# Scan layer and attention layer, each followed by a mixture of experts

A Trainium2 kernel in Tile, and a series of changes to it. Each change is traced through the code, then its result is given.

The kernel runs B = 8 batches of T = 512 tokens through a scan layer and then an attention layer, each followed by two shared experts and sixteen routed ones. Activations are normalized by the vector engine, turned so that channels lie on partitions by tensor engine transposes into PSUM (`turned`), and multiplied there with weights held in SBUF. The work of several batches is written as generators, and `beside` always steps the one whose finished fraction is smallest, so a place such as 0.28 is issued before 0.29. Tiles come from tagged pools, among them `kb4` with KB = 9 slots and `col` with COLS = 6. Tracked reads and writes of those tiles order the engines and the DMAs.

## The inputs

The reference program's inputs, by name, type and shape:

~~~text
L0_attn_a_x: float32 [8, 512, 256]
L0_attn_a_Win: float32 [256, 512]
L0_attn_a_bin_: float32 [512]
L0_attn_a_Bp: float32 [512, 16]
L0_attn_a_Cp: float32 [16, 512]
L0_attn_a_Dp: float32 [512]
L0_attn_a_Wout: float32 [512, 256]
L0_attn_a_bout: float32 [256]
L0_attn_b_Wqkv: float32 [768, 256]
L0_attn_b_Wout: float32 [256, 256]
L0_ffn_router_w: float32 [16, 256]
L0_ffn_bias: float32 [16]
L0_ffn_gate_w: float32 [16, 256, 256]
L0_ffn_up_w: float32 [16, 256, 256]
L0_ffn_down_w: float32 [16, 256, 256]
L0_ffn_sh_gate_w: float32 [256, 512]
L0_ffn_sh_up_w: float32 [256, 512]
L0_ffn_sh_down_w: float32 [512, 256]
~~~

## The kernel

This version passes the check below. Parts that the changes do not touch are left out, as marked.

~~~python
from contextlib import ExitStack, nullcontext
import numpy as np
import concourse.bass as bass
import concourse.tile as tile
from concourse import mybir
from concourse.masks import make_identity
from concourse._compat import with_exitstack
FP = mybir.dt.float32
AF = mybir.ActivationFunctionType
ALU = mybir.AluOpType
AX = mybir.AxisListType
P = 128
SQ = 32
QUAD = P // SQ
B, T, D = 8, 512, 256
NT = T // P
KD = D // P
DI, DS = 512, 16
NI = DI // P
DECAY = 0.9
H, DK = 16, 16
HG = 4
NO = H * DK // P
VC = DK + 1
E, F = 16, 256
NSH = 2
KF = F // P
EG, TKG, TK = 4, 2, 4
EPG = E // EG
ROUTE_SCALE = 2.5
NTOK = B * T
BLK = P
NBLK = (TK * NTOK - E) // BLK + E
REG = NTOK + BLK
LIKELY = TK * NTOK // BLK + E // 2
NROW = E * REG + BLK
SAME = 4
ROW = D + 2 * TK + SAME
HALF = ROW + D
NJ = NTOK // BLK
DONE = [min(E * (b + 1) * NT, NBLK) for b in range(B)]
CAND = NJ * E // P
WEXP = 2 * KD * F + KF * D
I32 = mybir.dt.int32
U32 = mybir.dt.uint32
EPS = 1e-5
CLIP = 10.0
KB, COLS = 9, 6
HALVED = 1597463007.0
PACE = 2
SENT = 4
HELD = 6
AHEAD = 6
BY_PE = 3
SUMMED = {0: DONE[0], 1: 76, 2: 88, 3: 110, 4: 127}
PICKS = 5
ES, QK = 6, 6
ATT_SCALE = 0.25
TOP, LOW = float(np.exp(CLIP)), float(np.exp(-CLIP))
BANKS = [((0,), 4 * P), ((3, 1), 4 * P), ((2,), 2 * P)]
# ... lines 61 to 83 left out
):
    nc = tc.nc
    const = ctx.enter_context(tc.tile_pool(name="const", bufs=1))
    xpool = ctx.enter_context(tc.tile_pool(name="xpool", bufs=3))
    work = ctx.enter_context(tc.tile_pool(name="work", bufs=2))
    small = ctx.enter_context(tc.tile_pool(name="small", bufs=2))
    stage, instead = {}, {}
    def bank(shape, name: str, kind: str = "one"):
        kind = instead.get(kind, kind)
        return stage[kind].tile(shape, FP, tag=kind, name=name)
    def banks_of(**many):
        pools = ExitStack()
        for kind, bufs in many.items():
            stage[kind] = pools.enter_context(
                tc.tile_pool(name=f"ps_{kind}", bufs=bufs, space=bass.MemoryType.PSUM)
            )
        return pools
    dram = ctx.enter_context(tc.tile_pool(name="dram", bufs=1, space=bass.MemoryType.DRAM))
    xg = [dram.tile([NROW, ROW], FP, name=f"xg_{i}") for i in range(2)]
    parts = [[dram.tile([NTOK + BLK, D], FP, name=f"part_{i}_{j}") for j in range(2)] for i in range(2)]
    x_tiles = {}
    def values(name: str):
        return work.tile([P, NT * (H * VC + 32 - VC)], FP, tag="v", name=name)
    def load_x(b: int):
        x_sb = xpool.tile([P, NT, D], FP, tag="x", name=f"x_{b}")
        x_tiles[b] = x_sb
        src = x_in[b].rearrange("(t p) d -> p t d", p=P)
        if b == 0:
            for t in range(NT):
                (nc.scalar if t % 2 else nc.sync).dma_start(out=x_sb[:, t, :], in_=src[:, t, :])
            return None
        return nc.sync.dma_start(out=x_sb, in_=src)
    def rows_of(part, b: int):
        return part[b * T : (b + 1) * T, :].rearrange("(t p) d -> p t d", p=P)
    def load_sum(i: int, b: int, more, queue=nc.sync):
        x_sb = xpool.tile([P, NT, D], FP, tag="x", name=f"x{i}_{b}")
# ... lines 120 to 129 left out
    ident = const.tile([P, P], FP, name="ident")
    make_identity(nc, ident)
    w_scan = const.tile([P, 2 * KD * DI], FP, tag="w_sa", name="w_scan")
    w_in_sb = w_scan[:, 0 : KD * DI].rearrange("p (k i) -> p k i", k=KD)
    nc.scalar.dma_start(out=w_in_sb, in_=w_in.rearrange("(k p) i -> p k i", p=P))
    b_in_sb = const.tile([P, NI], FP, name="b_in_sb")
    nc.gpsimd.dma_start(out=b_in_sb, in_=b_in.rearrange("(c p) -> p c", p=P))
    d_sb = const.tile([P, NI], FP, name="d_sb")
    nc.gpsimd.dma_start(out=d_sb, in_=d_skip.rearrange("(c p) -> p c", p=P))
    bc_parts = work.tile([P, 3, NI, DS], FP, tag="col", name="bc_parts", bufs=COLS)
    bp_sb, cp_sb, bc_all = (bc_parts[:, n] for n in range(3))
    nc.gpsimd.dma_start(out=bp_sb, in_=b_proj.rearrange("(c p) j -> p c j", p=P))
    nc.gpsimd.dma_start(out=cp_sb, in_=c_proj_t.rearrange("(c p) j -> p c j", p=P))
    w_out_sb = w_scan[:, KD * DI :].rearrange("p (c d) -> p c d", c=NI)
    nc.scalar.dma_start(out=w_out_sb, in_=w_out.rearrange("(c p) d -> p c d", p=P))
    b_out_sb = const.tile([P, D], FP, name="b_out_sb")
    nc.gpsimd.dma_start(out=b_out_sb, in_=b_out.partition_broadcast(P))
    load_x(1)
    rw_sb = const.tile([P, KD, SQ], FP, name="rw_sb")
    nc.gpsimd.memset(rw_sb, 0.0)
    nc.gpsimd.dma_start(out=rw_sb[:, :, 0:E], in_=router_t.rearrange("(k p) e -> p k e", p=P))
    rb_sb = const.tile([P, E], FP, name="rb_sb")
    nc.gpsimd.dma_start(out=rb_sb, in_=route_bias.partition_broadcast(P))
    pending = []
    def by_vector(op, *args):
        pending.append(lambda: tc.keep_in_program_order(op(*args)))
    sg_sb = const.tile([P, KD, NSH * F], FP, name="sg_sb")
    su_sb = const.tile([P, KD, NSH * F], FP, name="su_sb")
    sd_sb = const.tile([P, NSH * KF, D], FP, name="sd_sb")
    def load_shared():
        nc.sync.dma_start(out=sg_sb, in_=sh_gate_w.rearrange("(k p) f -> p k f", p=P))
        nc.sync.dma_start(out=su_sb, in_=sh_up_w.rearrange("(k p) f -> p k f", p=P))
        nc.sync.dma_start(out=sd_sb, in_=sh_down_w.rearrange("(k p) d -> p k d", p=P))
    shared = [
        (None, sg_sb[:, :, s * F : (s + 1) * F], su_sb[:, :, s * F : (s + 1) * F], sd_sb[:, s * KF : (s + 1) * KF, :])
        for s in range(NSH)
    ]
    w_all = const.tile([P, E * WEXP], FP, name="w_all")
    def load_expert(e: int):
        at = e * WEXP
        gu = w_all[:, at : at + 2 * KD * F].rearrange("p (s k f) -> p s k f", k=KD, s=2)
        nc.sync.dma_start(out=gu[:, 0], in_=gate_w[e].rearrange("(p k) f -> p k f", p=P))
        nc.sync.dma_start(out=gu[:, 1], in_=up_w[e].rearrange("(p k) f -> p k f", p=P))
        nc.sync.dma_start(
            out=w_all[:, at + 2 * KD * F : at + WEXP].rearrange("p (k d) -> p k d", k=KF),
            in_=down_w[e].rearrange("(k p) d -> p k d", p=P),
        )
    before = const.tile([P, EG, EG], FP, name="before")
# ... lines 178 to 187 left out
    neg_half = const.tile([P, NT], FP, name="neg_half")
    nc.gpsimd.memset(neg_half, -0.5)
    decay = const.tile([P, 1], FP, name="decay")
    nc.vector.memset(decay, DECAY)
    begun = const.tile([P, 1], FP, name="begun")
    nc.scalar.activation(begun, decay, AF.Sigmoid)
    by_vector(nc.vector.tensor_mul, bc_all, bp_sb, cp_sb)
    bc_sb = const.tile([P, NI], FP, name="bc_sb")
    by_vector(nc.vector.tensor_reduce, bc_sb, bc_all, AX.X, ALU.add)
    def load_attention_weights():
        w_att = const.tile([P, KD * 4 * D], FP, tag="w_sa", name="w_att")
        wqkv_sb = w_att[:, 0 : KD * 3 * D].rearrange("p (k e) -> p k e", k=KD)
        nc.sync.dma_start(out=wqkv_sb, in_=wqkv_t.rearrange("(k p) e -> p k e", p=P))
        wo_sb = w_att[:, KD * 3 * D :].rearrange("p (k d) -> p k d", k=KD)
        nc.sync.dma_start(out=wo_sb, in_=wo_t.rearrange("(k p) d -> p k d", p=P))
        return wqkv_sb, wo_sb
    parity = const.tile([P, 2], FP, name="parity")
    by_vector(
        nc.vector.tensor_reduce, parity, ident.rearrange("p (q w c) -> p w q c", q=HG, w=2), AX.XY, ALU.add
    )
    causal = const.tile([P, 2, P], FP, name="causal")
    nc.gpsimd.memset(causal, TOP)
    nc.gpsimd.affine_select(
        out=causal, in_=causal, compare_op=ALU.is_ge, fill=0.0, base=0, pattern=[[0, 2], [1, P]], channel_multiplier=-1
    )
    tri = const.tile([P, P], FP, name="tri")
    nc.gpsimd.memset(tri, 1.0)
    nc.gpsimd.affine_select(
        out=tri, in_=tri, compare_op=ALU.is_gt, fill=0.0, base=0, pattern=[[1, P]], channel_multiplier=-1
    )
    ones = const.tile([P, P], FP, name="ones")
    nc.gpsimd.memset(ones, 1.0)
    numbers = const.tile([P, E], FP, name="numbers")
    nc.gpsimd.iota(numbers, [[1, E]], base=0, channel_multiplier=0, allow_small_or_imprecise_dtypes=True)
    region = const.tile([P, E], FP, name="region")
    for e in range(E):
        nc.gpsimd.memset(region[:, e : e + 1], float(e * REG))
    steps = const.tile([P, NJ], FP, name="steps")
    nc.gpsimd.iota(steps, [[BLK, NJ]], base=0, channel_multiplier=0, allow_small_or_imprecise_dtypes=True)
    number = const.tile([P, NBLK], FP, name="number")
    nc.gpsimd.iota(number, [[1, NBLK]], base=0, channel_multiplier=0, allow_small_or_imprecise_dtypes=True)
    mine = const.tile([P, E], FP, name="mine")
    by_vector(nc.vector.tensor_reduce, mine, ident.rearrange("p (g e) -> p e g", e=E), AX.X, ALU.add)
    groups = const.tile([P, P // E], FP, name="groups")
    by_vector(nc.vector.tensor_reduce, groups, ident.rearrange("p (g e) -> p g e", e=E), AX.X, ALU.add)
    cand_e = const.tile([P, 1], FP, name="cand_e")
    spelled = const.tile([P, E], FP, name="spelled")
    by_vector(nc.vector.tensor_mul, spelled, mine, numbers)
    by_vector(nc.vector.tensor_reduce, cand_e, spelled, AX.X, ALU.add)
    cand_j = const.tile([P, CAND], FP, name="cand_j")
# ... lines 238 to 241 left out
    below = const.tile([P, E], FP, name="below")
    by_vector(nc.vector.tensor_scalar, below, numbers, cand_e, None, ALU.is_lt)
    cand_at = const.tile([P, 2, CAND], FP, name="cand_at")
# ... lines 245 to 250 left out
    zeros = const.tile([P, ROW], FP, name="zeros")
# ... lines 252 to 265 left out
        def steps():
            for piece in pieces:
                yield from piece.steps
        return Piece(sum(piece.columns for piece in pieces), steps())
    def beside(*pieces):
        def steps():
            done = dict.fromkeys(range(len(pieces)), 0)
            while done:
                k = min(done, key=lambda k: done[k] / pieces[k].columns)
                step = next(pieces[k].steps, None)
                if step is None:
                    del done[k]
                else:
                    done[k] += step
                    yield step
        return Piece(sum(piece.columns for piece in pieces), steps())
    def timed(steps, *places):
        def scaled():
            now = 0
            for place in places:
                yield place - now
                now = place
                next(steps)
            for _ in steps:
                pass
        return Piece(1, scaled())
    def spread(first: float, last: float, many: int):
        return [first + (last - first) * k / many for k in range(many)]
    def some(steps, many: int):
        for _ in range(many):
            yield next(steps)
    def issue(piece):
        for _ in piece.steps:
            pass
    wide = []
    def turned(src, tag: str, into, copies, home=None, past=None):
        rows = src()
        if home is None:
            dst = work.tile([P, KD, T], FP, tag="kb4", name=f"xT_{tag}", bufs=KB)
        else:
            dst = home(f"xT_{tag}")
        into(dst)
        for k in range(KD):
            pt = bank([P, NT, P], f"pt_{tag}_{k}")
            for t in range(NT):
                with tc.issue_after(past[-1].ins) if past else nullcontext():
                    nc.tensor.transpose(pt[:, t, :], rows[:, t, k * P : (k + 1) * P], ident)
            flat = pt.rearrange("p t q -> p (t q)")
            copies[k](dst[:, k, :], flat)
            yield T // 2
    by_both = (nc.scalar.copy, nc.vector.tensor_copy)
    by_scalar = (nc.scalar.copy, nc.scalar.copy)
    def normed(b: int, tag: str, place, by_vector: bool = False, pinned: bool = False, past=lambda: None):
        keep = tc.keep_in_program_order if pinned else lambda made: made
        x_sb = x_tiles[b]
        stats = small.tile([P, NT, 6], FP, tag="stats", name=f"stats_{tag}")
        mv = small.tile([P, NT, 2], FP, tag="mv", name=f"mv_{tag}")
        for t in range(NT):
            keep(nc.vector.bn_stats(stats[:, t, :], x_sb[:, t, :]))
            keep(nc.vector.bn_aggr(mv[:, t, :], stats[:, t, :]))
            yield
        rstd = small.tile([P, NT], FP, tag="rstd", name=f"rstd_{tag}")
        if by_vector:
            var = small.tile([P, NT], FP, tag="var", name=f"var_{tag}", bufs=1)
            keep(nc.vector.tensor_scalar(var, mv[:, :, 1], EPS, None, ALU.add))
            bits = small.tile([P, NT], I32, tag="bits", name=f"bits_{tag}", bufs=1)
            keep(nc.vector.tensor_scalar(bits, var.bitcast(I32), 1, None, ALU.logical_shift_right))
            keep(nc.vector.tensor_scalar(rstd.bitcast(I32), bits, -1.0, HALVED, ALU.mult, ALU.add))
            off = small.tile([P, NT], FP, tag="off", name=f"off_{tag}", bufs=1)
            for _ in range(3):
                keep(nc.vector.tensor_mul(off, rstd, rstd))
                keep(nc.vector.scalar_tensor_tensor(off, off, -0.5, var, ALU.mult, ALU.mult))
                keep(nc.vector.scalar_tensor_tensor(rstd, off, 1.5, rstd, ALU.add, ALU.mult))
            yield
        else:
            nc.vector.tensor_scalar(rstd, mv[:, :, 1], EPS, None, ALU.add)
            nc.gpsimd.tensor_tensor(rstd, rstd, neg_half, ALU.pow)
        xn = place()
        for t in range(NT):
            with tc.issue_after(past().ins) if past() is not None else nullcontext():
                keep(
                    nc.vector.tensor_scalar(
                        xn[:, t, :], x_sb[:, t, :], mv[:, t, 0:1], rstd[:, t : t + 1], ALU.subtract, ALU.mult
                    )
                )
            yield
    def kb4(name: str):
        return work.tile([P, NT, D], FP, tag="kb4", name=name, bufs=KB)
    def add_projection(b: int, lhs_of, w_sb, n: int, tag: str):
        x_sb = x_tiles[b]
        for half in range(2):
            py = bank([P, 2, D], f"py_{tag}_{half}")
            for j in range(2):
                t = 2 * half + j
                for c in range(n):
                    nc.tensor.matmul(
                        py[:, j, :],
                        lhsT=lhs_of(c)[:, t * P : (t + 1) * P],
# ... lines 364 to 367 left out
                yield n * D
            rows = x_sb[:, 2 * half : 2 * half + 2, :]
            nc.vector.tensor_add(rows, py, rows)
    class Scan:
        mixture, ahead, copies = 0, 1, by_scalar
        early = 0
        norms, scores, choose = (0.08, 0.2, 0.32, 0.4), (0.48, 0.52, 0.61, 0.66), (0.71, 0.97)
        last_rows, last_scores = (0.26, 0.33), (0.43, 0.46)
        def load(self, b: int):
            if b + 1 < B and b > 0:
                with tc.issue_after(load_x(b + 1).ins):
                    for load in later[b - 1 :: shares]:
                        load()
        def end(self):
            pass
        def project(self, b: int, xnT):
            def steps():
                x_sb = x_tiles[b]
                for t in range(NT):
                    nc.gpsimd.tensor_add(x_sb[:, t, :], x_sb[:, t, :], b_out_sb)
                    yield 1
            return xnT, Piece(NT, steps())
        def main(self, b: int, xnT):
            tag = f"s{b}"
            def steps():
                y_sb = []
                for c in range(NI):
                    pz = bank([P, T], f"pz_{tag}_{c}")
                    for k in range(KD):
                        nc.tensor.matmul(
                            pz,
                            lhsT=w_in_sb[:, k, c * P : (c + 1) * P],
                            rhs=xnT[:, k, :],
                            start=(k == 0),
                            stop=(k == KD - 1),
                        )
                    bias = b_in_sb[:, c : c + 1]
                    xi = work.tile([P, T], FP, tag="col", name=f"xi_{tag}_{c}", bufs=COLS)
                    nc.scalar.activation(xi, pz, AF.Sigmoid, bias=bias)
                    nc.vector.scalar_tensor_tensor(xi, pz, bias, xi, ALU.add, ALU.mult)
                    state = work.tile([P, T], FP, tag="col", name=f"state_{tag}_{c}", bufs=COLS)
                    nc.vector.tensor_tensor_scan(state, decay.to_broadcast([P, T]), xi, 0.0, ALU.mult, ALU.add)
                    nc.scalar.mul(xi, xi, d_sb[:, c : c + 1])
                    if c % 2 == 0:
                        y_sb.append(work.tile([P, 2, T], FP, tag="kb4", name=f"y_{tag}_{c}", bufs=KB))
                    nc.vector.scalar_tensor_tensor(
                        y_sb[-1][:, c % 2, :], state, bc_sb[:, c : c + 1], xi, ALU.mult, ALU.add
                    )
                    yield KD * T
                yield NI * T
                yield from add_projection(b, lambda c: y_sb[c // 2][:, c % 2, :], w_out_sb, NI, tag)
            return Piece((KD + 1) * NI * T + NT * NI * D, steps())
    def kept(values, rows: int, n: int, most: int, tag: str):
        sel = small.tile([P, rows, n], FP, tag=f"sel{n}", name=f"sel_{tag}")
        step = min(rows, T // (n * n))
        for r in range(0, rows, step):
# ... lines 424 to 427 left out
            gt = work.tile([P, step, n, n], FP, tag="col", name=f"gt_{tag}_{r}", bufs=COLS)
            eq = work.tile([P, step, n, n], FP, tag="col", name=f"eq_{tag}_{r}", bufs=COLS)
# ... lines 430 to 439 left out
    class Route:
        def __init__(self, i: int, b: int, copies):
            self.i, self.b, self.tag, self.copies = i, b, f"m{i}_{b}", copies
            self.held = {}
            self.rest = choices(i, b, self.tag, self.held, b < B - 1)
        def place(self):
            rows = work.tile([P, NT, ROW], FP, tag="rows", name=f"sorted_{self.tag}")
            tc.keep_in_program_order(
                nc.gpsimd.iota(
                    rows[:, :, D + 2 * TK :].bitcast(I32), [[P, NT], [0, SAME]], base=self.b * T, channel_multiplier=1
                )
            )
            self.held["rows"] = rows
            return rows[:, :, 0:D]
        def norm(self, by_vector: bool = False):
            past = (lambda: gained.get(self.b - 1)) if self.i == 0 else lambda: None
            return normed(self.b, self.tag, self.place, by_vector, past=past)
        def scores(self):
            yield from turned(
                lambda: self.held["rows"][:, :, 0:D],
                self.tag,
                lambda xnT: self.held.update(xnT=xnT),
                self.copies,
                past=wide if self.i == 0 and self.b == B - 2 else None,
            )
            yield from logits(self.i, self.b, self.tag, self.held)
    def logits(i: int, b: int, tag: str, held):
        xnT = held["xnT"]
        pl = bank([P, NT, SQ], f"pl_{tag}")
        for k in range(KD):
            for j in range(QUAD):
                nc.tensor.matmul(
                    pl[j * SQ : (j + 1) * SQ, :, :],
                    lhsT=rw_sb[:, k, :],
                    rhs=xnT[:, k, :].rearrange("p (t j s) -> p j t s", j=QUAD, s=SQ)[:, j],
                    start=(k == 0),
                    stop=(k == KD - 1),
                    tile_position=(0, j * SQ),
                )
        for _ in range(NT):
            yield
        turned_pl = work.tile([P, NT, SQ], FP, tag="col", name=f"logit_{tag}", bufs=COLS)
        nc.vector.transpose(turned_pl, pl)
        pl = turned_pl[:, :, 0:E]
        score = small.tile([P, NT, E], FP, tag="score", name=f"score_{tag}")
        if i == 0:
            nc.scalar.activation(score, pl, AF.Sigmoid)
        else:
            nc.scalar.activation(score, pl, AF.Exp, scale=-1.0)
            nc.vector.tensor_scalar(score, score, 3.0e38, 1.0, ALU.min, ALU.add)
            nc.vector.reciprocal(score, score)
        held["score"] = score
    def choices(i: int, b: int, tag: str, held, paced: bool):
        rows, score = held["rows"], held["score"]
        s = small.tile([P, NT, E], FP, tag="s", name=f"s_{tag}")
        nc.vector.tensor_add(s, score, rb_sb.unsqueeze(1).to_broadcast([P, NT, E]))
        s4 = s.rearrange("p t (g i) -> p (t g) i", i=EPG)
        hi = small.tile([P, NT * EG, 2], FP, tag="hi", name=f"hi_{tag}")
        lo = small.tile([P, NT * EG, 2], FP, tag="lo", name=f"lo_{tag}")
        nc.vector.tensor_tensor(hi, s4[:, :, 0:2], s4[:, :, 2:4], ALU.max)
        nc.vector.tensor_tensor(lo, s4[:, :, 0:2], s4[:, :, 2:4], ALU.min)
        top = small.tile([P, NT * EG, 3], FP, tag="top", name=f"top_{tag}")
# ... lines 502 to 505 left out
        group = small.tile([P, NT, EG], FP, tag="group", name=f"group_{tag}")
# ... lines 507 to 513 left out
        best = small.tile([P, NT, 8], FP, tag="best", name=f"best_{tag}")
        which = small.tile([P, NT, 8], U32, tag="which", name=f"which_{tag}")
# ... lines 516 to 523 left out
        pick = work.tile(shape, FP, tag="col", name=f"pick_{tag}", bufs=COLS)
# ... lines 525 to 531 left out
        sel = small.tile([P, NT, E], FP, tag="sel", name=f"sel_{tag}")
# ... lines 533 to 539 left out
        row = small.tile([P, NT + 1, E], FP, tag="row", name=f"row_{tag}", bufs=3)
# ... lines 541 to 544 left out
        if i == 1 and b in SUMMED:
            upto[b] = small.tile([1, E], FP, tag=f"upto_{b}", name=f"upto_{b}", bufs=1)
            nc.vector.tensor_copy(upto[b], row[0:1, NT, :])
        where = small.tile([P, NT, E], FP, tag="where", name=f"where_{tag}", bufs=1)
        nc.vector.tensor_add(where, pr[:, 0], row[:, 0:NT, :])
        yield
        def of_choices(values, tag: str):
            found = work.tile(shape, FP, tag="col", name=f"found_{tag}", bufs=COLS)
# ... lines 553 to 557 left out
            got = small.tile([P, NT, TK], FP, tag="choices", name=f"choices_{tag}")
            nc.vector.tensor_reduce(got, found, AX.X, ALU.add)
            return got
        slots = small.tile([P, NT * TK], U32, tag="slots", name=f"slots_{tag}")
# ... lines 562 to 566 left out
        den = small.tile([P, NT], FP, tag="den", name=f"den_{tag}")
# ... lines 568 to 574 left out
        for t in range(NT):
            for k in range(TK):
# ... lines 577 to 589 left out
                yield
    def free(group: str, made):
        tc.declare_no_dep(made.ins, group=group, reason="rows of their own")
        tc.add_to_no_dep_group(group, made.ins)
    def blocks(i: int, table):
        tag = f"b{i}"
        ends = small.tile([1, E], I32, tag="ends", name=f"ends_{tag}", bufs=1)
# ... lines 597 to 607 left out
        n = small.tile([P, E], FP, tag="n", name=f"n_{tag}", bufs=1)
        nc.vector.tensor_sub(n, counts[i], region)
        shape = [P, E, NTOK // BLK]
        more = work.tile(shape, FP, tag="col", name=f"more_{tag}", bufs=COLS)
# ... lines 612 to 614 left out
        nb = small.tile([P, E], FP, tag="nb", name=f"nb_{tag}", bufs=1)
        nc.vector.tensor_reduce(nb, more, AX.X, ALU.add)
        total = small.tile([P, 1], FP, tag="total", name=f"total_{tag}", bufs=1)
        nc.vector.tensor_reduce(total, nb, AX.X, ALU.add)
        many = small.tile([1, 1], I32, tag="many", name=f"many_{tag}", bufs=1)
# ... lines 620 to 624 left out
        has = work.tile(shape, FP, tag="col", name=f"has_{tag}", bufs=COLS)
        nc.vector.tensor_tensor(has, each, place, ALU.is_gt)
        ahead = work.tile(shape, FP, tag="col", name=f"ahead_{tag}", bufs=COLS)
        nc.vector.tensor_tensor(ahead, each, place, ALU.min)
        also = work.tile(shape, FP, tag="col", name=f"also_{tag}", bufs=COLS)
# ... lines 630 to 632 left out
        at = small.tile([P, 2, CAND], FP, tag="at", name=f"at_{tag}", bufs=1)
# ... lines 634 to 639 left out
        chosen = work.tile(shape, FP, tag="kb4", name=f"chosen_{tag}", bufs=KB)
# ... lines 641 to 652 left out
        expert = small.tile([P, NBLK], FP, tag="expert", name=f"expert_{tag}", bufs=1)
        nc.scalar.copy(expert, pe)
        lines = work.tile([1, 2, NBLK], I32, tag="col", name=f"lines_{tag}", bufs=COLS)
        for which in range(2):
# ... lines 657 to 663 left out
            else:
                behind_all = small.tile([1, NBLK], FP, tag="spare", name=f"spare_{tag}", bufs=1)
# ... lines 666 to 671 left out
    def routed(i: int, table, beside):
        weight_at, row_at, expert, many, _ = table
        ACT, DVE = mybir.EngineType.Activation, mybir.EngineType.DVE
        PE, SP = mybir.EngineType.PE, mybir.EngineType.SP
# ... lines 676 to 699 left out
        def load(n: int):
            if n not in held:
                places(n)
            if n < 2:
                rows = work.tile([P, NT, ROW], FP, tag="rows", name=f"rows_{i}_{n}")
                rows = rows.rearrange("p t c -> p (t c)")[:, 0:HALF]
            else:
                if n % 2 == 0:
                    pairs[:] = [work.tile([P, 2, HALF], FP, tag="kb4", name=f"rows_{i}_{n}", bufs=KB)]
# ... lines 709 to 720 left out
        def fetch(n: int):
            if n == 0:
                both = xpool.tile([P, NT, D], FP, tag="x", name=f"both_{i}").rearrange("p t d -> p (t d)")
            for half, (copy, name) in enumerate(((nc.scalar.copy, "gate"), (nc.vector.tensor_copy, "up"))):
# ... lines 725 to 727 left out
                else:
                    here = work.tile([P, KD * F], FP, tag="col", name=f"{name}_{i}_{n}", bufs=COLS)
                copy(here, w_all[:, bass.ds(held[n][0] + half * KD * F, KD * F)])
                held[n].append(here)
        def turn(n: int):
            rows = held[n][2]
            xT = rows[:, ROW : ROW + D]
            if n in heads:
                pt = bank([P, KD, P], f"pt_{i}_{n}", "misc")
                for k in range(KD):
                    nc.tensor.transpose(pt[:, k, :], rows[:, 0:D].rearrange("p (q k) -> p k q", k=KD)[:, k], ident)
                nc.scalar.copy(xT, pt.rearrange("p k q -> p (k q)"))
            else:
                with tc.issue_after(acts[-1].ins) if acts else nullcontext():
                    turns[n] = nc.vector.transpose(
                        xT.rearrange("p (k b s) -> p k b s", k=KD, b=QUAD),
                        rows[:, 0:D].rearrange("p (b i k) -> p k b i", b=QUAD, k=KD),
                    )
        def up(n: int):
# ... lines 747 to 764 left out
            gain = small.tile([P, TK + 1], FP, tag="gain", name=f"gain_{i}_{n}", bufs=4)
# ... lines 766 to 834 left out
    def shared_experts(i: int, b: int, xnT_of, tanh: bool):
        tag = f"m{i}_{b}"
        def steps():
            xnT = xnT_of()
            acts = []
            for n in range(NSH):
                _, g_sb, u_sb, _ = shared[n]
                act = work.tile([P, KF, T], FP, tag="kb4", name=f"act_{tag}_{n}", bufs=KB)
                acts.append(act)
                for f in range(KF):
                    pair = [bank([P, T], f"pg_{tag}_{n}_{f}_{which}") for which in range(2)]
                    for dst, w in zip(pair, (g_sb, u_sb)):
                        for k in range(KD):
                            made = nc.tensor.matmul(
                                dst,
                                lhsT=w[:, k, f * P : (f + 1) * P],
                                rhs=xnT[:, k, :],
                                start=(k == 0),
                                stop=(k == KD - 1),
                            )
                        wide[:] = [made]
                        if dst is pair[0]:
                            yield KD * T
                    ph, pu = pair
                    sig = work.tile([P, T], FP, tag="col", name=f"sig_{tag}_{n}_{f}", bufs=COLS)
                    if tanh:
                        nc.scalar.activation(sig, ph, AF.Tanh, scale=0.5)
                        nc.vector.scalar_tensor_tensor(sig, sig, 1.0, ph, ALU.add, ALU.mult)
                        nc.vector.scalar_tensor_tensor(act[:, f, :], sig, 0.5, pu, ALU.mult, ALU.mult)
                    else:
                        nc.scalar.activation(sig, ph, AF.Sigmoid)
                        nc.vector.tensor_mul(sig, ph, sig)
                        nc.vector.tensor_mul(act[:, f, :], pu, sig)
                    yield KD * T
            y_sb = kb4(f"ys_{tag}")
            for half in range(2):
                py = bank([P, 2, D], f"pd_{tag}_{half}")
                for j in range(2):
                    t = 2 * half + j
                    for n in range(NSH):
                        for f in range(KF):
                            nc.tensor.matmul(
                                py[:, j, :],
                                lhsT=acts[n][:, f, t * P : (t + 1) * P],
                                rhs=shared[n][3][:, f, :],
                                start=(n == 0 and f == 0),
                                stop=(n == NSH - 1 and f == KF - 1),
                            )
                    yield NSH * KF * D
                nc.scalar.copy(y_sb[:, 2 * half : 2 * half + 2, :], py)
            (nc.gpsimd if b == B - 1 else nc.sync).dma_start(out=rows_of(parts[i][1], b), in_=y_sb)
        return Piece(NSH * KF * (2 * KD * T + NT * D), steps())
    first_expert = E - -(-(ES + QK) * NT * D // WEXP)
    spots = {"es": [0, ES, 0], "qk": [ES, QK, 0]}
    def spot(kind: str, rows: int):
        first, many, n = spots[kind]
        spots[kind][2] = (n + 1) % many
        at = first_expert * WEXP + (first + n) * NT * D
        return w_all[:, at : at + NT * D].rearrange("p (a b) -> p a b", a=rows)
    class Attention:
        mixture, ahead, copies = 1, 2, by_both
        early = 2
        norms, scores, choose = (0.0, 0.12, 0.2, 0.28), (0.42, 0.46, 0.55, 0.6), (0.66, 0.95)
        last_rows, last_scores = (0.2, 0.28), (0.35, 0.38)
        def end(self):
            for e in range(first_expert, E):
                load_expert(e)
        def load(self, b: int):
            return load_sum(0, b, kb4(f"more0_{b}"))
        def project(self, b: int, xnT):
            tag = f"a{b}"
            q_sb = spot("qk", NO)
            k_sb = [spot("qk", NO) for _ in range(2)]
            v_sb = values(f"v_{tag}").rearrange("p (t c) -> p t c", t=NT)
            def steps():
                nc.gpsimd.memset(v_sb, 1.0)
                for o in range(NO):
                    for which in range(2):
                        pq = bank([P, T], f"pq_{tag}_{o}_{which}")
                        for k in range(KD):
                            nc.tensor.matmul(
                                pq,
                                lhsT=wqkv_sb[:, k, which * D + o * P : which * D + (o + 1) * P],
                                rhs=xnT[:, k, :],
                                start=(k == 0),
                                stop=(k == KD - 1),
                            )
                        if which == 0:
                            nc.scalar.copy(q_sb[:, o, :], pq)
                        else:
                            nc.scalar.mul(k_sb[0][:, o, :], pq, parity[:, 0:1])
                            nc.vector.tensor_scalar(k_sb[1][:, o, :], pq, parity[:, 1:2], None, ALU.mult)
                        yield KD * T
                for h in range(2):
                    pv = bank([P, 2, D], f"pv_{tag}_{h}")
                    for j in range(2):
                        t = 2 * h + j
                        for k in range(KD):
                            nc.tensor.matmul(
                                pv[:, j, :],
                                lhsT=xnT[:, k, t * P : (t + 1) * P],
                                rhs=wqkv_sb[:, k, 2 * D : 3 * D],
                                start=(k == 0),
                                stop=(k == KD - 1),
                            )
                        nc.scalar.copy(
                            v_sb[:, t, 0 : H * VC].rearrange("p (h c) -> p h c", c=VC)[:, :, 0:DK],
                            pv[:, j, :].rearrange("p (h c) -> p h c", c=DK),
                        )
                        yield KD * D
            return (q_sb, k_sb, v_sb), Piece(2 * NO * KD * T + NT * KD * D, steps())
        def main(self, b: int, made):
# ... lines 947 to 949 left out
            def weights(o: int, w: int, i: int, at):
                tiles, cols = BANKS[i]
                ps, es = [], []
                for two in range(2):
# ... lines 954 to 957 left out
                    else:
                        es.append(work.tile([P, 2, cols], FP, tag="col", name=f"es_{name}", bufs=COLS))
# ... lines 960 to 989 left out
            def mix(o: int, w: int, i: int, at):
                if i == 0:
                    at["po"] = bank([P, T], f"po_{tag}_{o}_{w}")
                for c in BANKS[i][0]:
                    for j in range(HG):
                        h = 8 * o + 2 * j + w
                        nc.tensor.matmul(
                            at["po"][32 * j : 32 * j + 32, c * P : T],
                            lhsT=v_sb[:, c, h * VC : h * VC + 32],
                            rhs=at[c, j],
                            start=(c == order[0]),
                            stop=(c == order[-1]),
                            tile_position=(0, 32 * j),
                        )
                return len(BANKS[i][0]) * T
            def share(o: int, w: int, at):
                tr = work.tile([P, T // SQ, SQ], FP, tag="col", name=f"tr_{tag}_{o}_{w}", bufs=COLS)
                nc.vector.transpose(tr.rearrange("p q c -> p (q c)"), at["po"])
                rec = small.tile([P, T // SQ], FP, tag="rec", name=f"rec_{tag}_{o}_{w}")
                nc.vector.reciprocal(rec, tr[:, :, DK])
                both = held.setdefault(o, tr)
                nc.vector.tensor_mul(
                    both[:, :, w * DK : (w + 1) * DK],
                    tr[:, :, 0:DK],
                    rec.unsqueeze(2).to_broadcast([P, T // SQ, DK]),
                )
                if w == 1:
                    nc.vector.transpose(held["oT"][:, o, :], both.rearrange("p q c -> p (q c)"))
            def steps():
                held["oT"] = work.tile([P, NO, T], FP, tag="kb4", name=f"oT_{tag}", bufs=KB)
                groups = [(o, w, {}) for o in range(NO) for w in range(2)]
                close = 1 < b < B - 1
                last = None
                for o, w, at in groups:
                    for i in range(len(BANKS)):
                        columns = weights(o, w, i, at)
                        if last is not None and not close:
                            yield columns
                            columns = 0
                        if last is not None:
                            columns += mix(*last[0:2], i, last[2])
                        yield columns
                    if last is not None:
                        share(*last)
                        yield 0
                    last = o, w, at
                for i in range(len(BANKS)):
                    yield mix(*last[0:2], i, last[2])
                share(*last)
                yield 0
                yield from add_projection(b, lambda c: held["oT"][:, c, :], wo_sb, KD, tag)
            return Piece(2 * NO * 2 * NT * T + NT * KD * D, steps())
    ready, unturned = {}, {}
    def prepared(b: int):
        first = DONE[b]
        def free_home(kind: str, name: str):
            if kind == "v":
                return values(name)[:, 0 : NT * D].rearrange("p (t d) -> p t d", t=NT)
            return work.tile([P, NT, ROW], FP, tag="rows", name=name)
        held = {}
        def place():
            held["xn"] = free_home("v", f"early_{b}")
            return held["xn"]
        steps = []
        def begin():
            held["added"] = load_sum(0, b, free_home("v", f"more_{b}"))
# ... lines 1056 to 1059 left out
        def step(many: int):
            for _ in range(many):
                next(steps[-1], None)
        def turn():
            def home(name: str):
                tile = free_home("rows", name)
                return tile.rearrange("p t c -> p (t c)")[:, 0 : KD * T].rearrange("p (k q) -> p k q", k=KD)
            steps.append(turned(lambda: held["xn"], f"l1_{b}", lambda xnT: ready.update({b: xnT}), by_both, home))
# ... lines 1068 to 1074 left out
        else:
            def turn_later():
                turn()
                yield from steps[-1]
            unturned[b] = turn_later()
        return after
    def stretch(layer):
        i = layer.mixture
        xT, xn, made, routes, sends = {}, {}, {}, {}, []
        def norm(b: int, first: bool = False):
            def place():
                xn[b] = kb4(f"xn_{i}_{b}")
                return xn[b]
            return normed(b, f"l{i}_{b}", place, first, first)
        def turn(b: int, copies=layer.copies):
            return turned(lambda: xn.pop(b), f"l{i}_{b}", lambda xnT: xT.update({b: xnT}), copies)
        def project(b: int):
            made[b], piece = layer.project(b, xT.pop(b))
            return piece
        def store(b: int):
            nc.sync.dma_start(out=rows_of(parts[i][0], b), in_=x_tiles[b])
        def experts(b: int):
            return shared_experts(i, b, lambda: routes.pop(b).held["xnT"], i == 1)
        for b in range(layer.ahead):
            if b < layer.early:
                if b in unturned:
                    issue(Piece(0, unturned.pop(b)))
                xT[b] = ready.pop(b)
            else:
                layer.load(b)
                first = i == 0 and b == 0
                issue(Piece(0, norm(b, first)))
# ... lines 1107 to 1131 left out
        for b in range(1 if begun else 0, B):
# ... lines 1133 to 1149 left out
            if b > 0:
                r = start_route(b - 1)
                if last:
                    pieces.append(timed(r.norm(), *spread(0.0, 0.12, NT), *spread(*layer.last_rows, NT)))
                else:
                    first, then, rows, full = layer.norms
                    pieces.append(timed(r.norm(), *spread(first, then, NT), *spread(rows, full, NT)))
                sends.append(r.rest)
                if last:
                    pieces += [
                        timed(r.scores(), *layer.last_scores, *spread(0.5, 0.56, NT)),
                        timed(some(r.rest, PICKS), *spread(0.57, 0.67, PICKS - 1), 0.76),
                        timed(some(r.rest, 3 + SENT), 0.79, 0.81, 0.83, *spread(0.85, 1.0, SENT)),
                    ]
                else:
                    pieces += [
                        timed(r.scores(), *layer.scores[:2], *spread(*layer.scores[2:], NT)),
                        timed(some(r.rest, PICKS), *spread(*layer.choose, PICKS)),
                    ]
            if nxt < B:
                added = layer.load(nxt)
                if added is not None:
                    pieces.append(timed(added, 0.24, 0.28))
                pieces += [
                    timed(norm(nxt), *spread(0.32, 0.44, NT), *spread(0.56, 0.64, NT)),
                    timed(turn(nxt), 0.75, 0.79),
                ]
            issue(beside(*pieces))
            if layer.ahead == 1 and nxt < B:
                issue(project(nxt))
            if i == 0 and b == 2:
                for make in pending:
                    make()
        layer.end()
        r = start_route(B - 1)
        chain = 3 + PICKS
        issue(
            beside(
                behind(rest, experts(B - 2)),
                timed(r.norm(by_vector=True), *spread(0.0, 0.05, 2 * NT)),
                timed(sends.pop(), *spread(0.0, 0.5, NT * TK - SENT)),
                timed(r.scores(), 0.2, 0.22, *spread(0.28, 0.33, NT)),
# ... lines 1192 to 1212 left out
    with banks_of(big0=2, big1=2, misc=2, y=2):
        beside = (nc.sync, nc.sync)
        def sum_of(b: int, homes, queues=(nc.sync, nc.scalar)):
            both = []
            for j, queue in enumerate(queues):
# ... lines 1218 to 1222 left out
            return both
        def add_up(b: int, both, queues=(nc.sync, nc.scalar)):
            added = nc.vector.tensor_add(both[0], both[0], both[1])
            if queues is beside:
# ... lines 1227 to 1229 left out
        def early(b: int):
            def homes(j: int):
                tile = xpool.tile([P, NT, D], FP, tag="x", name=f"sum_{b}_0") if j == 0 else values(f"sum_{b}_1")
# ... lines 1233 to 1237 left out
        late = small.tile([1, 1], I32, tag="late", name="late", bufs=1)
        lates = small.tile([1, len(SUMMED)], FP, tag="lates", name="lates", bufs=1)
        nc.gpsimd.memset(lates, 0.0)
        def check(b: int):
            nb = table[4]
            one = small.tile([1, E + 2], FP, tag="one", name=f"one_{b}", bufs=1)
# ... lines 1244 to 1246 left out
            more = work.tile(shape, FP, tag="col", name=f"above_{b}", bufs=COLS)
# ... lines 1248 to 1255 left out
        def checked():
            any_late = small.tile([1, 1], FP, tag="any_late", name="any_late", bufs=1)
# ... lines 1258 to 1267 left out
        def at_the_end(b: int):
            add_up(b, sum_of(b, lambda j: work.tile([P, NT * D], FP, tag="kb4", name=f"sum_{b}_{j}", bufs=KB)))
# ... lines 1270 to 1282 left out
_INS = [
# ... lines 1284 to 1302 left out
def kernel(**inputs):
# ... lines 1304 to 1308 left out
    for name, turned in _INS:
# ... lines 1310 to 1312 left out
        args.append(nc.dram_tensor(f"in_{name}_dram", a.shape, mybir.dt.from_np(a.dtype), kind="ExternalInput").ap())
    args.append(nc.dram_tensor("out_0_dram", (B, T, D), FP, kind="ExternalOutput").ap())
# ... lines 1315 to 1319 left out
~~~

## The check

Each version is built for the chip and then run in the instruction-level simulator with its race detector on. The run must end, and the outputs must be finite and agree with the reference within bounds. A version can fail by a data race (a PSUM bank conflict among them), a semaphore race, a deadlock, NaN or inf, wrong values, a read of memory that it has not written, or a refusal by the build. The simulator fills memory that was never written with NaN and refuses most reads of bytes that still belong to an earlier tile. Tile gives a tile its slot at its first write; tiles of one tag take their slots in the order in which the code first writes them, while other ready work may be reordered; a deadlock over slots is found when the kernel is built.

## Change 1, to the kernel above

This one passes the check and is taken as given; a later change starts from it.

~~~diff
--- before.py
+++ after.py
@@ -313,6 +313,26 @@
             flat = pt.rearrange("p t q -> p (t q)")
             copies[k](dst[:, k, :], flat)
             yield T // 2
+    def by_shares(src, tag: str, into, into_rows: bool):
+        rows = src()
+        through = dram.tile([T, D], FP, name=f"through_{tag}")
+        nc.sync.dma_start(out=through.rearrange("(t p) d -> p t d", p=P), in_=rows)
+        share = rows.rearrange("p t d -> p (t d)") if into_rows else kb4(f"share_{tag}").rearrange("p t d -> p (t d)")
+        for a in range(QUAD):
+            nc.sync.dma_start(
+                out=share[a * SQ : (a + 1) * SQ, :].rearrange("s (g c) -> s g c", g=T // SQ),
+                in_=through[:, a * KD * SQ : (a + 1) * KD * SQ].rearrange("(g s) c -> s g c", s=SQ),
+            )
+        yield 0
+        dst = work.tile([P, KD, T], FP, tag="kb4", name=f"xT_{tag}", bufs=KB)
+        into(dst)
+        for half in range(2):
+            g = slice(half * T // SQ // 2, (half + 1) * T // SQ // 2)
+            nc.vector.transpose(
+                dst.rearrange("p k (g s) -> p k g s", s=SQ)[:, :, g],
+                share.rearrange("p (g i k) -> p k g i", i=SQ, k=KD)[:, :, g],
+            )
+        yield 0
     by_both = (nc.scalar.copy, nc.vector.tensor_copy)
     by_scalar = (nc.scalar.copy, nc.scalar.copy)
     def normed(b: int, tag: str, place, by_vector: bool = False, pinned: bool = False, past=lambda: None):
~~~

## Change 2, on top of change 1

~~~diff
--- before.py
+++ after.py
@@ -131,7 +131,7 @@
     make_identity(nc, ident)
     w_scan = const.tile([P, 2 * KD * DI], FP, tag="w_sa", name="w_scan")
     w_in_sb = w_scan[:, 0 : KD * DI].rearrange("p (k i) -> p k i", k=KD)
-    nc.scalar.dma_start(out=w_in_sb, in_=w_in.rearrange("(k p) i -> p k i", p=P))
+    nc.scalar.dma_start(out=w_in_sb, in_=w_in.rearrange("(p k) i -> p k i", p=P))
     b_in_sb = const.tile([P, NI], FP, name="b_in_sb")
     nc.gpsimd.dma_start(out=b_in_sb, in_=b_in.rearrange("(c p) -> p c", p=P))
     d_sb = const.tile([P, NI], FP, name="d_sb")
@@ -147,7 +147,7 @@
     load_x(1)
     rw_sb = const.tile([P, KD, SQ], FP, name="rw_sb")
     nc.gpsimd.memset(rw_sb, 0.0)
-    nc.gpsimd.dma_start(out=rw_sb[:, :, 0:E], in_=router_t.rearrange("(k p) e -> p k e", p=P))
+    nc.gpsimd.dma_start(out=rw_sb[:, :, 0:E], in_=router_t.rearrange("(p k) e -> p k e", p=P))
     rb_sb = const.tile([P, E], FP, name="rb_sb")
     nc.gpsimd.dma_start(out=rb_sb, in_=route_bias.partition_broadcast(P))
     pending = []
@@ -157,8 +157,8 @@
     su_sb = const.tile([P, KD, NSH * F], FP, name="su_sb")
     sd_sb = const.tile([P, NSH * KF, D], FP, name="sd_sb")
     def load_shared():
-        nc.sync.dma_start(out=sg_sb, in_=sh_gate_w.rearrange("(k p) f -> p k f", p=P))
-        nc.sync.dma_start(out=su_sb, in_=sh_up_w.rearrange("(k p) f -> p k f", p=P))
+        nc.sync.dma_start(out=sg_sb, in_=sh_gate_w.rearrange("(p k) f -> p k f", p=P))
+        nc.sync.dma_start(out=su_sb, in_=sh_up_w.rearrange("(p k) f -> p k f", p=P))
         nc.sync.dma_start(out=sd_sb, in_=sh_down_w.rearrange("(k p) d -> p k d", p=P))
     shared = [
         (None, sg_sb[:, :, s * F : (s + 1) * F], su_sb[:, :, s * F : (s + 1) * F], sd_sb[:, s * KF : (s + 1) * KF, :])
@@ -197,7 +197,7 @@
     def load_attention_weights():
         w_att = const.tile([P, KD * 4 * D], FP, tag="w_sa", name="w_att")
         wqkv_sb = w_att[:, 0 : KD * 3 * D].rearrange("p (k e) -> p k e", k=KD)
-        nc.sync.dma_start(out=wqkv_sb, in_=wqkv_t.rearrange("(k p) e -> p k e", p=P))
+        nc.sync.dma_start(out=wqkv_sb, in_=wqkv_t.rearrange("(p k) e -> p k e", p=P))
         wo_sb = w_att[:, KD * 3 * D :].rearrange("p (k d) -> p k d", k=KD)
         nc.sync.dma_start(out=wo_sb, in_=wo_t.rearrange("(k p) d -> p k d", p=P))
         return wqkv_sb, wo_sb
@@ -309,7 +309,7 @@
             pt = bank([P, NT, P], f"pt_{tag}_{k}")
             for t in range(NT):
                 with tc.issue_after(past[-1].ins) if past else nullcontext():
-                    nc.tensor.transpose(pt[:, t, :], rows[:, t, k * P : (k + 1) * P], ident)
+                    nc.tensor.transpose(pt[:, t, :], rows[:, t, :].rearrange("p (q k) -> p k q", k=KD)[:, k], ident)
             flat = pt.rearrange("p t q -> p (t q)")
             copies[k](dst[:, k, :], flat)
             yield T // 2
@@ -389,7 +389,7 @@
             rows = x_sb[:, 2 * half : 2 * half + 2, :]
             nc.vector.tensor_add(rows, py, rows)
     class Scan:
-        mixture, ahead, copies = 0, 1, by_scalar
+        mixture, ahead, copies, turns = 0, 1, by_scalar, (0.75, 0.79)
         early = 0
         norms, scores, choose = (0.08, 0.2, 0.32, 0.4), (0.48, 0.52, 0.61, 0.66), (0.71, 0.97)
         last_rows, last_scores = (0.26, 0.33), (0.43, 0.46)
@@ -474,7 +474,13 @@
         def norm(self, by_vector: bool = False):
             past = (lambda: gained.get(self.b - 1)) if self.i == 0 else lambda: None
             return normed(self.b, self.tag, self.place, by_vector, past=past)
-        def scores(self):
+        def scores(self, shares: bool = False):
+            if shares:
+                yield from by_shares(
+                    lambda: self.held["rows"][:, :, 0:D], self.tag, lambda xnT: self.held.update(xnT=xnT), False
+                )
+                yield from logits(self.i, self.b, self.tag, self.held)
+                return
             yield from turned(
                 lambda: self.held["rows"][:, :, 0:D],
                 self.tag,
@@ -912,9 +918,9 @@
         at = first_expert * WEXP + (first + n) * NT * D
         return w_all[:, at : at + NT * D].rearrange("p (a b) -> p a b", a=rows)
     class Attention:
-        mixture, ahead, copies = 1, 2, by_both
+        mixture, ahead, copies, turns = 1, 2, by_both, (0.65, 0.85)
         early = 2
-        norms, scores, choose = (0.0, 0.12, 0.2, 0.28), (0.42, 0.46, 0.55, 0.6), (0.66, 0.95)
+        norms, scores, choose = (0.0, 0.12, 0.2, 0.28), (0.29, 0.45, 0.55, 0.6), (0.66, 0.95)
         last_rows, last_scores = (0.2, 0.28), (0.35, 0.38)
         def end(self):
             for e in range(first_expert, E):
@@ -1107,6 +1113,8 @@
                 return xn[b]
             return normed(b, f"l{i}_{b}", place, first, first)
         def turn(b: int, copies=layer.copies):
+            if i == 1 and b >= layer.ahead:
+                return by_shares(lambda: xn.pop(b), f"l{i}_{b}", lambda xnT: xT.update({b: xnT}), True)
             return turned(lambda: xn.pop(b), f"l{i}_{b}", lambda xnT: xT.update({b: xnT}), copies)
         def project(b: int):
             made[b], piece = layer.project(b, xT.pop(b))
@@ -1183,7 +1191,7 @@
                     ]
                 else:
                     pieces += [
-                        timed(r.scores(), *layer.scores[:2], *spread(*layer.scores[2:], NT)),
+                        timed(r.scores(i == 1), *layer.scores[:2], *spread(*layer.scores[2:], NT)),
                         timed(some(r.rest, PICKS), *spread(*layer.choose, PICKS)),
                     ]
             if nxt < B:
@@ -1192,7 +1200,7 @@
                     pieces.append(timed(added, 0.24, 0.28))
                 pieces += [
                     timed(norm(nxt), *spread(0.32, 0.44, NT), *spread(0.56, 0.64, NT)),
-                    timed(turn(nxt), 0.75, 0.79),
+                    timed(turn(nxt), *layer.turns),
                 ]
             issue(beside(*pieces))
             if layer.ahead == 1 and nxt < B:
~~~

The change loads five weight tensors as (p k), makes turned take every KD-th column, and sends some mixture 1 turns through by_shares. Two things are to be checked: whether turned and by_shares both place channels on partitions as every weight multiplied with their output does, and whether share and dst in by_shares get kb4 slots without waiting on accesses that come after them.

`turned` transposes the columns `"p (q k) -> p k q"` picks, so partition p of `dst[:, k, :]` holds channel 2p + k. In `by_shares`, reload a puts `through[32g + s, 64a + c]` on partition 32a + s, column 64g + c. The Trainium skill ("VectorE: DVE Perf Modes") says the vector transpose works in 32×32 blocks, so partition 32a + i receives channel 64a + 2i + k, again 2p + k. `w_in_sb`, `rw_sb`, `sg_sb`, `su_sb` and `wqkv_sb` all hold row 2p + k at [p, k]. Both turns agree with them.

The rows of a mixture 1 route that goes through `by_shares` are written by 0.26 and turned from 0.29; `xn` is written by 0.62 and turned from 0.65, with its own tile as `share`. `through` and `share` are tracked tiles, so the reloads wait for the first DMA and the transposes for the reloads.

Of the 9 `kb4` slots, `more0` (done at 0.28), the route's `share` (0.29 to 0.45) and `xn` (from 0.56) need one in turn. `ys` starts after the experts' last read of their `xnT`: one more. Two `act`, the newer route `xnT`, two layer `xT` and `oT` bring the total to 8, so no first write waits on a later access.

Verdict: it passes the check.

Result: the version passed the check.

## Change 3, to the kernel above

~~~diff
--- before.py
+++ after.py
@@ -147,7 +147,7 @@
     load_x(1)
     rw_sb = const.tile([P, KD, SQ], FP, name="rw_sb")
     nc.gpsimd.memset(rw_sb, 0.0)
-    nc.gpsimd.dma_start(out=rw_sb[:, :, 0:E], in_=router_t.rearrange("(k p) e -> p k e", p=P))
+    nc.gpsimd.dma_start(out=rw_sb[:, :, 0:E], in_=router_t.rearrange("(p k) e -> p k e", p=P))
     rb_sb = const.tile([P, E], FP, name="rb_sb")
     nc.gpsimd.dma_start(out=rb_sb, in_=route_bias.partition_broadcast(P))
     pending = []
~~~

The load of router_t into rw_sb now splits the channel rows as (p k) instead of (k p). Two things are to be checked: whether columns E to SQ of rw_sb are still zero when logits reads them, and whether rw_sb[:, k, :] holds on each partition the row of the channel that xnT[:, k, :] carries there.

`nc.gpsimd.memset(rw_sb, 0.0)` writes all of `rw_sb`, and the DMA that follows writes only `rw_sb[:, :, 0:E]`, 16 of the 32 columns. The two writes overlap in one tracked tile, so the DMA is ordered behind the memset. Columns 16 to 31 stay zero, and `logits` keeps only `turned_pl[:, :, 0:E]` in any case. This place holds.

The DMA now puts row 2p + k of `router_t` at `rw_sb[p, k, :]`. `Route.scores` gets `xnT` from `turned`, which transposes columns `k * P : (k + 1) * P`, so partition p of `xnT[:, k, :]` carries channel 128k + p. The two indices are equal only at k = 0, p = 0 and at k = 1, p = 127, so 254 of the 256 products in every logit pair a weight with another channel.

The logits of both mixtures are wrong but finite. `choices` selects experts and weights from `score`, so tokens are sent to the wrong experts with the wrong gains, and the routed sum added to the output is wrong.

Verdict: it gives wrong values.

Result: the version gave wrong values.

~~~text
output 0 (8, 512, 256): relative error 4.422e-02 (under 2e-2 is asked for); farthest at (0, 331, 165): -0.37799590826034546 for -0.10297869145870209
~~~

## Change 4, to the kernel above

~~~diff
--- before.py
+++ after.py
@@ -1003,20 +1003,20 @@
                         )
                 return len(BANKS[i][0]) * T
             def share(o: int, w: int, at):
-                tr = work.tile([P, T // SQ, SQ], FP, tag="col", name=f"tr_{tag}_{o}_{w}", bufs=COLS)
-                nc.vector.transpose(tr.rearrange("p q c -> p (q c)"), at["po"])
-                rec = small.tile([P, T // SQ], FP, tag="rec", name=f"rec_{tag}_{o}_{w}")
-                nc.vector.reciprocal(rec, tr[:, :, DK])
-                both = held.setdefault(o, tr)
+                oT = work.tile([P, T], FP, tag="col", name=f"oT_{tag}_{o}_{w}", bufs=COLS)
+                nc.scalar.copy(oT, at["po"])
+                pt = bank([P, NT, HG, 32], f"pto_{tag}_{o}_{w}")
+                for t in range(NT):
+                    nc.tensor.transpose(pt[:, t].rearrange("p j c -> p (j c)"), oT[:, t * P : (t + 1) * P], ident)
+                rec = small.tile([P, NT, HG], FP, tag="rec", name=f"rec_{tag}_{o}_{w}")
+                nc.vector.reciprocal(rec, pt[:, :, :, DK])
                 nc.vector.tensor_mul(
-                    both[:, :, w * DK : (w + 1) * DK],
-                    tr[:, :, 0:DK],
-                    rec.unsqueeze(2).to_broadcast([P, T // SQ, DK]),
+                    held["o"].rearrange("p t (o j w c) -> p t o j w c", o=NO, j=HG, w=2)[:, :, o, :, w, :],
+                    pt[:, :, :, 0:DK],
+                    rec.unsqueeze(3).to_broadcast([P, NT, HG, DK]),
                 )
-                if w == 1:
-                    nc.vector.transpose(held["oT"][:, o, :], both.rearrange("p q c -> p (q c)"))
             def steps():
-                held["oT"] = work.tile([P, NO, T], FP, tag="kb4", name=f"oT_{tag}", bufs=KB)
+                held["o"] = kb4(f"o_{tag}")
                 groups = [(o, w, {}) for o in range(NO) for w in range(2)]
                 close = 1 < b < B - 1
                 last = None
@@ -1031,14 +1031,16 @@
                         yield columns
                     if last is not None:
                         share(*last)
-                        yield 0
+                        yield T // 2
                     last = o, w, at
                 for i in range(len(BANKS)):
                     yield mix(*last[0:2], i, last[2])
                 share(*last)
-                yield 0
+                yield T // 2
+                yield from turned(lambda: held["o"], f"o{tag}", lambda oT: held.update(oT=oT), by_both)
                 yield from add_projection(b, lambda c: held["oT"][:, c, :], wo_sb, KD, tag)
-            return Piece(2 * NO * 2 * NT * T + NT * KD * D, steps())
+            each = 2 * NT * T + T // 2
+            return Piece(2 * NO * each + KD * T // 2 + NT * KD * D, steps())
     ready, unturned = {}, {}
     def prepared(b: int):
         first = DONE[b]
~~~

In attention, share now copies po to SBUF, transposes it on the tensor engine and normalizes into held["o"], which turned then transposes into oT. Two things are to be checked: whether the (o j w c) columns of held["o"] reach oT in the row order of wo_sb, and whether the pto_ banks and the extra kb4 tile get slots without waiting on accesses that come after them.

Row 32j + c of `at["po"]` belongs to head h = 8o + 2j + w, with the sum at c = `DK`. The four transposes move it to `pt[:, t, j, c]`, tokens on partitions, and `tensor_mul` writes it to column 128o + 32j + 16w + c = 16h + c of `held["o"]`. Four shares fill all 256 columns before `turned` puts column 128k + p at [p, k]. `wo_sb`, loaded as `(k p)`, holds row 128k + p there, so the order matches.

`po` and `pto_` are both banks of kind "one". `nc.scalar.copy(oT, at["po"])` is the last access of `po` and precedes the first transpose, so that slot can serve. `pt` is read out inside `share`, with no yield between.

In `kb4`, `held["o"]` and the turned `oT` need two slots. Beside them stand one older layer `xT`, the next batch's `xn` and `xT`, the newer route `xnT`, two `act`, and either the experts' `xnT` or `ys`, which is first written after that `xnT` is last read. That makes 9, and KB is 9.

Verdict: it passes the check.

Result: the version passed the check.

## Change 5, on top of change 2

~~~diff
--- before.py
+++ after.py
@@ -131,7 +131,7 @@
     make_identity(nc, ident)
     w_scan = const.tile([P, 2 * KD * DI], FP, tag="w_sa", name="w_scan")
     w_in_sb = w_scan[:, 0 : KD * DI].rearrange("p (k i) -> p k i", k=KD)
-    nc.scalar.dma_start(out=w_in_sb, in_=w_in.rearrange("(p k) i -> p k i", p=P))
+    nc.scalar.dma_start(out=w_in_sb, in_=w_in.rearrange("(k p) i -> p k i", p=P))
     b_in_sb = const.tile([P, NI], FP, name="b_in_sb")
     nc.gpsimd.dma_start(out=b_in_sb, in_=b_in.rearrange("(c p) -> p c", p=P))
     d_sb = const.tile([P, NI], FP, name="d_sb")
~~~

The load of w_in into w_in_sb goes back to splitting rows as (k p), while the other loads and turned stay as they are. Two things are to be checked: whether the DMA fills all of w_in_sb without reaching the w_out_sb part of w_scan, and whether w_in_sb[:, k, :] and the xnT[:, k, :] made by turned hold the same channel on each partition.

`w_scan` has 2 × KD × DI = 2048 columns. `w_in_sb` is columns 0 to 1023, seen as [128, 2, 512], and `"(k p) i -> p k i"` delivers exactly that shape. `w_out_sb` is columns 1024 to 2047 and has its own DMA of 4 × 256 elements on each partition. All of `w_in_sb` is written and the other half is untouched, so this place holds.

With `(k p)`, `w_in_sb[p, k, :]` holds row 128k + p. In the version it starts from, `turned` transposes `rows[:, t, :].rearrange("p (q k) -> p k q", k=KD)[:, k]`, so partition p of `xnT[:, k, :]` holds channel 2p + k. `Scan.main` contracts the two over p and k. They name the same channel only at k = 0, p = 0 and at k = 1, p = 127; the other 254 products are mispaired.

`pz` is thus a wrong, finite sum for every chunk and batch. It feeds the gate, the scan and the projection that `add_projection` adds to `x_sb`, so wrong values reach the output.

Verdict: it gives wrong values.

Result: the version gave wrong values.

~~~text
output 0 (8, 512, 256): relative error 6.782e-01 (under 2e-2 is asked for); farthest at (2, 370, 6): -2.8388946056365967 for 1.0613586902618408
~~~

## Change 6, on top of change 2

~~~diff
--- before.py
+++ after.py
@@ -389,7 +389,7 @@
             rows = x_sb[:, 2 * half : 2 * half + 2, :]
             nc.vector.tensor_add(rows, py, rows)
     class Scan:
-        mixture, ahead, copies, turns = 0, 1, by_scalar, (0.75, 0.79)
+        mixture, ahead, copies = 0, 1, by_scalar
         early = 0
         norms, scores, choose = (0.08, 0.2, 0.32, 0.4), (0.48, 0.52, 0.61, 0.66), (0.71, 0.97)
         last_rows, last_scores = (0.26, 0.33), (0.43, 0.46)
@@ -474,13 +474,7 @@
         def norm(self, by_vector: bool = False):
             past = (lambda: gained.get(self.b - 1)) if self.i == 0 else lambda: None
             return normed(self.b, self.tag, self.place, by_vector, past=past)
-        def scores(self, shares: bool = False):
-            if shares:
-                yield from by_shares(
-                    lambda: self.held["rows"][:, :, 0:D], self.tag, lambda xnT: self.held.update(xnT=xnT), False
-                )
-                yield from logits(self.i, self.b, self.tag, self.held)
-                return
+        def scores(self):
             yield from turned(
                 lambda: self.held["rows"][:, :, 0:D],
                 self.tag,
@@ -1191,7 +1185,7 @@
                     ]
                 else:
                     pieces += [
-                        timed(r.scores(i == 1), *layer.scores[:2], *spread(*layer.scores[2:], NT)),
+                        timed(r.scores(), *layer.scores[:2], *spread(*layer.scores[2:], NT)),
                         timed(some(r.rest, PICKS), *spread(*layer.choose, PICKS)),
                     ]
             if nxt < B:
@@ -1200,7 +1194,7 @@
                     pieces.append(timed(added, 0.24, 0.28))
                 pieces += [
                     timed(norm(nxt), *spread(0.32, 0.44, NT), *spread(0.56, 0.64, NT)),
-                    timed(turn(nxt), *layer.turns),
+                    timed(turn(nxt), 0.75, 0.79),
                 ]
             issue(beside(*pieces))
             if layer.ahead == 1 and nxt < B:
~~~

Route.scores always uses turned again, and turn(nxt) is timed at 0.75 and 0.79 for both layers, with by_shares kept for later mixture 1 turns. Two things are to be checked: whether xnT from turned has the channel order of rw_sb, sg_sb and su_sb, and whether by_shares at its new places still overwrites rows only after through holds them and finds a kb4 slot for dst.

`Route.scores` calls `turned`, whose `"p (q k) -> p k q"` slices leave channel 2p + k on partition p of `xnT[:, k, :]`. `rw_sb`, `sg_sb` and `su_sb` are loaded with `(p k)`, so [p, k] holds row 2p + k: the same channel. In mixture 1, before the last batch, the route's rows are written at 0.2 to 0.26, before the first transposes at 0.29.

For a later mixture 1 turn, `xn` is written by 0.62 and `by_shares` starts at 0.75. Its first DMA reads `rows` and writes `through`; the four reloads read `through` and write `rows`. The Trainium skill ("DMA: Bandwidth & Descriptors") says that sharing a queue does not order two DMAs, only a wait on completion does. Both tiles are tracked, so each reload gets that wait, and the transposes at 0.79 wait for the reloads.

`dst` then stands beside `xn`, the older layer `xT`, the newer route `xnT`, two `act`, `oT`, and either the experts' `xnT` or `ys`, which never overlap. That is 8 of 9 `kb4` slots.

Verdict: it passes the check.

Result: the version passed the check.
